# A change to a kernel

A Trainium2 kernel in Tile. Each change is traced through the code before it is run; then its result is given, and at the end why.

## The inputs

From the reference program:

~~~python
kernel_name = 'mk_perceiver_d1_seqx_r2_68bc5c'
~~~

The reference program's inputs, by name, type and shape:

~~~text
x: float32 [8, 64, 512]
ctx_1024: float32 [8, 1601, 512]
L0_xattn_W: float32 [512, 512]
L0_xattn_b: float32 [512]
L0_attn_wq: float32 [512, 1024]
L0_attn_wk: float32 [512, 1024]
L0_attn_wv: float32 [512, 1024]
L0_attn_wo: float32 [1024, 512]
L0_attn_proj: float32 [64, 64]
L0_attn_w1: float32 [512, 2048]
L0_attn_b1: float32 [2048]
L0_attn_w2: float32 [2048, 512]
L0_attn_b2: float32 [512]
L0_attn_g1: float32 [512]
L0_attn_beta1: float32 [512]
L0_attn_g2: float32 [512]
L0_attn_beta2: float32 [512]
L0_ffn_w_router: float32 [512, 8]
L0_ffn_w0: float32 [8, 512, 1024]
L0_ffn_w1: float32 [8, 512, 1024]
L0_ffn_wo: float32 [8, 1024, 512]
~~~

## The kernel

This version passes the check below. Parts that the changes do not touch are left out, as marked.

~~~python
from contextlib import ExitStack
import concourse.bass as bass
import concourse.tile as tile
from concourse import mybir
from concourse.masks import make_identity
from concourse._compat import with_exitstack
F32 = mybir.dt.float32
AF = mybir.ActivationFunctionType
ALU = mybir.AluOpType
AX = mybir.AxisListType
P = 128
B, S, D = 8, 64, 512
LK = 1601
NT = B * S // P
KC = D // P
GK = 512
NG = LK // GK
TAIL = LK - NG * GK
SW = -(-LK // 4)
WIDTHS = [min(SW, LK - SW * g) for g in range(4)]
H, DH = 16, 64
FF = 2048
NE, FE = 8, 1024
NQ = 4
FQ = FE // NQ
R = P // NQ
LN_EPS = 1e-5
RING = 13
AHEAD = 6
@with_exitstack
def perceiver_kernel(
    ctx: ExitStack,
    tc: tile.TileContext,
    x: bass.AP,
    context: bass.AP,
    context_t: bass.AP,
    xw: bass.AP,
    xw_t: bass.AP,
    xb: bass.AP,
    wq: bass.AP,
    wk: bass.AP,
    wv: bass.AP,
    wo: bass.AP,
    proj: bass.AP,
    w1: bass.AP,
    b1: bass.AP,
# ... lines 47 to 56 left out
):
    nc = tc.nc
    const = ctx.enter_context(tc.tile_pool(name="const", bufs=1))
    resid = ctx.enter_context(tc.tile_pool(name="resid", bufs=1))
    ring = ctx.enter_context(tc.tile_pool(name="ring", bufs=RING))
    tails = ctx.enter_context(tc.tile_pool(name="tails", bufs=4))
    small = ctx.enter_context(tc.tile_pool(name="small", bufs=2))
    banks = ctx.enter_context(ExitStack())
    ps = banks.enter_context(tc.tile_pool(name="ps", bufs=4, space=bass.MemoryType.PSUM))
    dram = ctx.enter_context(tc.tile_pool(name="dram", bufs=1, space=bass.MemoryType.DRAM))
    mn_dram = dram.tile([B * S, D], F32, name="mn_dram")
    def mm_bank(name):
        return ps.tile([P, 512], F32, tag="mm", name=name)
    def acc_bank(name):
        return ps.tile([P, 512], F32, tag="acc", name=name)
    xs = resid.tile([P, NT, D], F32, name="xs")
# ... lines 73 to 75 left out
    streamed, order, issued = {}, [], [0]
    def stream(key, src):
        order.append((key, src))
    def stream_transposed(t):
        for g, width in enumerate(WIDTHS):
            for h in range(2):
                src = context_t[2 * t + h, D * SW * g : D * (SW * g + width)]
                stream(("ctxT", t, g, h), src.rearrange("(p c k) -> p c k", p=P, c=KC))
# ... lines 84 to 93 left out
    def by_rows(w, r):
        return w[r * 512 : (r + 1) * 512, :].rearrange("(c p) n -> p c n", p=P)
    def by_cols(w, n):
        return w[:, n * 512 : (n + 1) * 512].rearrange("(c p) n -> p c n", p=P)
# ... lines 98 to 113 left out
    def issue_to(n):
        while issued[0] < min(n, len(order)):
            key, src = order[issued[0]]
            name = "_".join(str(k) for k in key)
            if key[0] == "tail":
                t_ = tails.tile([P, D], F32, tag="tail", name=name)
                nc.sync.dma_start(t_[:TAIL, :], src)
            elif key[0] == "ctxT":
                t_ = ring.tile([P, 4, WIDTHS[key[2]]], F32, tag="ring", name=name)
                nc.sync.dma_start(t_, src)
            else:
                t_ = ring.tile([P, 4, 512], F32, tag="ring", name=name)
                nc.sync.dma_start(t_, src)
            streamed[key] = t_
            issued[0] += 1
    def need(*key):
        issue_to(place[key] + 1 + AHEAD)
        return streamed[key]
    ident = const.tile([P, P], F32, name="ident")
    make_identity(nc, ident)
    eps = const.tile([P, 1], F32, name="eps")
    nc.gpsimd.memset(eps, LN_EPS)
    xb_bc = const.tile([P, D], F32, name="xb_bc")
    nc.gpsimd.dma_start(xb_bc, xb.partition_broadcast(P))
    b2_bc = const.tile([P, D], F32, name="b2_bc")
    nc.gpsimd.dma_start(b2_bc, b2.partition_broadcast(P))
    def columns(v, n, name):
        c = const.tile([P, n], F32, name=name)
        nc.gpsimd.dma_start(c, v.rearrange("(c p) -> p c", p=P))
        return c
# ... lines 144 to 148 left out
    router = const.tile([P, KC, NE], F32, name="router")
    nc.gpsimd.dma_start(router, w_router.rearrange("(c p) e -> p c e", p=P))
    proj2 = const.tile([P, P], F32, name="proj2")
# ... lines 152 to 154 left out
    mask = const.tile([P, P], F32, name="mask")
# ... lines 156 to 161 left out
        base=0,
        pattern=[[1, P]],
        channel_multiplier=-1,
    )
    nc.gpsimd.memset(mask[0:S, S:P], 0.0)
    enum = const.tile([P, NE], F32, name="enum")
    for e in range(NE):
        nc.gpsimd.memset(enum[:, e : e + 1], float(e - NE))
    ones = const.tile([P, P], F32, name="ones")
    nc.gpsimd.memset(ones, 1.0)
    earlier = const.tile([P, P], F32, name="earlier")
# ... lines 173 to 177 left out
        base=0,
        pattern=[[1, P]],
        channel_multiplier=-1,
    )
    slot = const.tile([P, B * S], F32, name="slot")
    nc.gpsimd.iota(
        slot, pattern=[[1, B * S]], base=1, channel_multiplier=0, allow_small_or_imprecise_dtypes=True
    )
    token = const.tile([P, NT], F32, name="token")
    nc.gpsimd.iota(
        token, pattern=[[P, NT]], base=1, channel_multiplier=1, allow_small_or_imprecise_dtypes=True
    )
    spare = const.tile([P, 1], F32, name="spare")
    nc.gpsimd.iota(
        spare, pattern=[[0, 1]], base=B * S, channel_multiplier=1, allow_small_or_imprecise_dtypes=True
    )
    fold = const.tile([P, R], F32, name="fold")
    nc.gpsimd.tensor_tensor(fold, ident[:, 0:R], ident[:, R : 2 * R], ALU.add)
    for q in range(2, NQ):
        nc.gpsimd.tensor_tensor(fold, fold, ident[:, q * R : (q + 1) * R], ALU.add)
    zero = const.tile([P, D], F32, name="zero")
    nc.gpsimd.memset(zero, 0.0)
    nc.gpsimd.dma_start(out[B * S :, :], zero)
    turn = [0]
    def evacuate(dst, src):
        turn[0] += 1
        if turn[0] % 2:
            nc.vector.tensor_copy(dst, src)
        else:
            nc.scalar.copy(dst, src)
    def layernorm(dst, src, name):
        mv = small.tile([P, NT, 2], F32, tag="mv", name=f"mv_{name}")
        for t in range(NT):
            st = small.tile([P, 6], F32, tag="st", name=f"st_{name}_{t}")
            nc.vector.bn_stats(st, src[:, t, :])
            nc.vector.bn_aggr(mv[:, t, :], st)
        std = small.tile([P, NT], F32, tag="std", name=f"std_{name}")
        nc.scalar.activation(std, mv[:, :, 1], AF.Sqrt, bias=eps)
        rstd = small.tile([P, NT], F32, tag="rstd", name=f"rstd_{name}")
        nc.vector.reciprocal(rstd, std)
        for t in range(NT):
            nc.vector.tensor_scalar(
                dst[:, t, :], src[:, t, :], mv[:, t, 0:1], rstd[:, t : t + 1], ALU.subtract, ALU.mult
            )
    def transposed(dst, src, name, scale=None, shift=None):
        for c in range(KC):
            bank = mm_bank(f"tr_{name}_{c}")
            for t in range(NT):
                nc.tensor.transpose(bank[:, t * P : (t + 1) * P], src[:, t, c * P : (c + 1) * P], ident)
            if scale is None:
                evacuate(dst[:, c, :], bank)
            else:
                nc.vector.tensor_scalar(
                    dst[:, c, :], bank, scale[:, c : c + 1], shift[:, c : c + 1], ALU.mult, ALU.add
                )
    with (
        tc.tile_pool(name="xa", bufs=1) as xa,
        tc.tile_pool(name="xa2", bufs=2) as xa2,
    ):
        w_sb = xa.tile([P, KC, D], F32, tag="w", name="w_sb")
        nc.sync.dma_start(w_sb, xw.rearrange("(c p) h -> p c h", p=P))
        issue_to(AHEAD)
        pn = xa.tile([P, NT, D], F32, tag="pn", name="pn")
        layernorm(pn, xs, "p")
        pb = xa.tile([P, NT], F32, name="pb")
        for t in range(NT):
            prod = xa2.tile([P, D], F32, tag="tmp", name=f"pb_{t}")
# ... lines 245 to 247 left out
        p_t = xa.tile([P, KC, B * S], F32, tag="pT", name="p_t")
        transposed(p_t, pn, "p")
        pw_t = xa.tile([P, KC, B * S], F32, tag="pn", name="pw_t")
# ... lines 251 to 261 left out
        w_t = xa.tile([P, KC, D], F32, tag="pT", name="w_t")
# ... lines 263 to 279 left out
        def attend(t, scores):
            negmax = small.tile([P, 1], F32, tag="negmax", name=f"negmax_{t}")
            nc.vector.tensor_reduce(negmax, scores, AX.X, ALU.max, negate=True)
            rowsum = small.tile([P, 1], F32, tag="rowsum", name=f"rowsum_{t}")
            nc.scalar.activation(scores, scores, AF.Exp, bias=negmax, accum_out=rowsum)
            rinv = small.tile([P, 1], F32, tag="rinv", name=f"rinv_{t}")
            nc.vector.reciprocal(rinv, rowsum)
            yield
            e_t = xa.tile([P, 4 * NG + 1, P], F32, tag="w", name=f"eT_{t}")
# ... lines 289 to 317 left out
            av_sb = xa2.tile([P, D], F32, tag="tmp", name=f"av_sb_{t}")
# ... lines 319 to 322 left out
            av_t = xa2.tile([P, KC, P], F32, tag="avT", name=f"avT_{t}")
# ... lines 324 to 327 left out
            o_sb = xa2.tile([P, D], F32, tag="tmp", name=f"o_sb_{t}")
# ... lines 329 to 332 left out
        for t in range(NT):
            scores = xa2.tile([P, LK], F32, tag="scores", name=f"scores_{t}")
# ... lines 335 to 341 left out
    with (
        tc.tile_pool(name="la", bufs=1) as la,
        tc.tile_pool(name="la2", bufs=2) as la2,
    ):
        xin = la.tile([P, NT, D], F32, name="xin")
        layernorm(xin, xs, "xin")
        hn = la.tile([P, NT, D], F32, tag="aT", name="hn")
        layernorm(hn, xin, "h")
        h_t = la.tile([P, KC, B * S], F32, tag="hT", name="h_t")
        transposed(h_t, hn, "h", g1_c, beta1_c)
        v_sb = la.tile([P, NT, H, DH + 1], F32, tag="v", name="v_sb")
# ... lines 353 to 368 left out
        a_t = la.tile([P, H * DH // P, B * S], F32, tag="aT", name="a_t")
        def features(j, which):
# ... lines 371 to 380 left out
            lin = la2.tile([P, B * S], F32, tag="lin", name=f"lin_{which}_{j}")
# ... lines 382 to 384 left out
            ex = la2.tile([P, B * S], F32, tag="ex", name=f"ex_{which}_{j}")
            nc.vector.tensor_scalar_min(ex, pr, 0.0)
            nc.scalar.activation(ex, ex, AF.Exp)
            phi = la2.tile([P, B * S], F32, tag=f"phi_{which}", name=f"phi_{which}_{j}")
            nc.vector.scalar_tensor_tensor(phi, pr, 0.0, ex, ALU.max, ALU.add)
            return phi
        def heads(j, q, k):
            at = la2.tile([P, NT, P], F32, tag="at", name=f"at_{j}")
            masked = []
            for r in range(2):
# ... lines 395 to 399 left out
                m = la2.tile([P, NT, P], F32, tag="masked", name=f"masked_{j}_{r}")
# ... lines 401 to 407 left out
            for r in range(2):
# ... lines 409 to 414 left out
                den = small.tile([P, NT], F32, tag="den", name=f"den_{j}_{r}")
                nc.vector.tensor_scalar_add(den, num[:, :, DH], 1e-6)
                rden = small.tile([P, NT], F32, tag="rden", name=f"rden_{j}_{r}")
# ... lines 418 to 428 left out
        before = None
# ... lines 430 to 448 left out
        h2n = la.tile([P, NT, D], F32, tag="aT", name="h2n")
        layernorm(h2n, xin, "h2")
        h2_t = la.tile([P, KC, B * S], F32, tag="hT", name="h2_t")
# ... lines 452 to 455 left out
        acc = [acc_bank(f"mlp_{t}") for t in range(NT)]
        def mlp_out(f, hid):
            w = need("w2", f // 4)
            for t in range(NT):
                nc.tensor.matmul(
                    acc[t],
                    hid[:, t * P : (t + 1) * P],
                    w[:, f % 4, :],
                    start=(f == 0),
                    stop=(f == FF // P - 1),
                )
        before = None
        for f in range(FF // P):
# ... lines 469 to 478 left out
            hid = la2.tile([P, B * S], F32, tag="lin", name=f"hid_sb_{f}")
# ... lines 480 to 486 left out
    with (
        tc.tile_pool(name="moe", bufs=1) as moe,
        tc.tile_pool(name="moe2", bufs=2) as moe2,
    ):
        mn = moe.tile([P, NT, D], F32, name="mn")
# ... lines 492 to 495 left out
        m_t = moe.tile([P, KC, B * S], F32, name="m_t")
        transposed(m_t, mn, "m")
        bank = mm_bank("router")
# ... lines 499 to 507 left out
        logits = moe.tile([P, NT, NE], F32, name="logits")
        nc.vector.tensor_copy(logits.rearrange("p t e -> p (t e)"), bank[:, : NT * NE])
        full = [P, NT, NE]
        enum_bc = enum[:, None, :].to_broadcast(full)
        def largest(values, name):
            top = moe.tile([P, NT], F32, name=f"top_{name}")
            nc.vector.tensor_reduce(top, values, AX.X, ALU.max)
            which = moe.tile(full, F32, name=f"which_{name}")
            nc.vector.tensor_tensor(which, values, top[:, :, None].to_broadcast(full), ALU.is_equal)
            nc.vector.tensor_tensor(which, which, enum_bc, ALU.mult)
            first = moe.tile([P, NT], F32, name=f"first_{name}")
            nc.vector.tensor_reduce(first, which, AX.X, ALU.min)
            onehot = moe.tile(full, F32, name=f"onehot_{name}")
            nc.vector.tensor_tensor(onehot, enum_bc, first[:, :, None].to_broadcast(full), ALU.is_equal)
            return top, onehot
        top1, hot1 = largest(logits, "1")
        rest = moe.tile(full, F32, name="rest")
        nc.vector.scalar_tensor_tensor(rest, hot1, -3.0e38, logits, ALU.mult, ALU.add)
        top2, hot2 = largest(rest, "2")
        e2 = moe.tile([P, NT], F32, name="e2")
        nc.vector.tensor_tensor(e2, top2, top1, ALU.subtract)
        nc.scalar.activation(e2, e2, AF.Exp)
        r1 = moe.tile([P, NT], F32, name="r1")
        nc.vector.tensor_scalar_add(r1, e2, 1.0)
        nc.vector.reciprocal(r1, r1)
        nc.vector.tensor_tensor(e2, e2, r1, ALU.mult)
        gating = moe.tile(full, F32, name="gating")
        nc.vector.tensor_tensor(gating, hot1, r1[:, :, None].to_broadcast(full), ALU.mult)
        hot2g = moe.tile(full, F32, name="hot2g")
        nc.vector.tensor_tensor(hot2g, hot2, e2[:, :, None].to_broadcast(full), ALU.mult)
        nc.vector.tensor_tensor(gating, gating, hot2g, ALU.add)
        member = moe.tile(full, F32, name="member")
        nc.vector.tensor_tensor(member, hot1, hot2, ALU.add)
        bank = mm_bank("ranks")
        for t in range(1, NT):
# ... lines 543 to 550 left out
        nc.tensor.matmul(
# ... lines 552 to 554 left out
            start=False,
            stop=True,
            skip_group_check=True,
        )
        rank = moe.tile(full, F32, name="rank")
        flat = "p t e -> p (t e)"
        nc.vector.scalar_tensor_tensor(
            rank.rearrange(flat), bank[:, : NT * NE], 1.0, member.rearrange(flat), ALU.add, ALU.mult
        )
        bank2 = mm_bank("counts")
        for t in range(NT):
            nc.tensor.matmul(
                bank2[:, :NE], ones, member[:, t, :], start=(t == 0), stop=(t == NT - 1)
            )
        counts = moe.tile([1, NE], mybir.dt.int32, name="counts")
        nc.vector.tensor_copy(counts, bank2[0:1, :NE])
        info = moe.tile([P, NT, NE, 2], F32, name="info")
        nc.vector.tensor_copy(info[:, :, :, 0], token[:, :, None].to_broadcast(full))
        nc.vector.tensor_copy(info[:, :, :, 1], gating)
        _, n_of = nc.values_load_multi_w_load_instructions(
            counts,
            min_val=0,
            max_val=B * S,
            skip_runtime_bounds_check_because="a count of the tokens' one-hot rows, at most one per token",
        )
        banks.close()
        pse = ctx.enter_context(tc.tile_pool(name="pse", bufs=1, space=bass.MemoryType.PSUM))
        def side_bank(side, name):
            return pse.tile([P, 512], F32, tag=f"mm{side}", bufs=3 - side, name=name)
        def y_bank(side, name):
            return pse.tile([P, 512], F32, tag=f"y{side}", name=name)
        def slots_of(pairs, name, kind=None, side="w"):
            n = len(pairs)
            kind = kind or name
            onehots = []
            for e, i in pairs:
                onehot = moe2.tile([P, NT, P], F32, tag="onehot", bufs=4, name=f"onehot_{e}_{i}")
                nc.vector.tensor_tensor(
                    onehot,
                    slot[:, i * P : (i + 1) * P][:, None, :].to_broadcast([P, NT, P]),
                    rank[:, :, e : e + 1].to_broadcast([P, NT, P]),
                    ALU.is_equal,
                )
                onehots.append(onehot)
            bank = y_bank(side, f"who_{name}")
            for k, (e, i) in enumerate(pairs):
                for t in range(NT):
                    nc.tensor.matmul(
                        bank[:, 2 * k : 2 * k + 2],
                        onehots[k][:, t, :],
                        info[:, t, e, :],
                        start=(t == 0),
                        stop=(t == NT - 1),
                    )
            who = moe2.tile([P, n, 2], F32, tag=f"who_{kind}", bufs=1, name=f"who_{name}")
            nc.vector.tensor_copy(who.rearrange("p n two -> p (n two)"), bank[:, : 2 * n])
            src = moe2.tile([P, n], mybir.dt.uint32, tag=f"src_{kind}", bufs=1, name=f"src_{name}")
            nc.vector.tensor_scalar(src, who[:, :, 0], 1.0, 0.0, ALU.subtract, ALU.max)
            none = moe2.tile([P, n], F32, tag=f"none_{kind}", bufs=1, name=f"none_{name}")
            nc.vector.tensor_scalar(none, who[:, :, 0], 0.0, None, ALU.is_equal)
            dst = moe2.tile([P, n], mybir.dt.uint32, tag=f"dst_{kind}", bufs=1, name=f"dst_{name}")
            nc.vector.scalar_tensor_tensor(dst, none, spare, src, ALU.mult, ALU.add)
            for k, pair in enumerate(pairs):
                slots[pair] = (src[:, k : k + 1], dst[:, k : k + 1], who[:, k, 1:2])
        slots, fetched, turned = {}, {}, {}
        def fetch(e, i, tag="xg"):
            xg = moe2.tile([P, D], F32, tag=tag, bufs=6 if tag == "xg" else 1, name=f"xg_{e}_{i}")
            nc.gpsimd.indirect_dma_start(
                out=xg,
                out_offset=None,
                in_=mn_dram,
                in_offset=bass.IndirectOffsetOnAxis(ap=slots[e, i][0], axis=0),
                bounds_check=B * S - 1,
                oob_is_err=True,
            )
            fetched[e, i] = xg
        def turn_tile(e, i, tag=None):
            xg = fetched[e, i]
            bank = y_bank("w", f"xgt_{e}_{i}") if tag is None else side_bank(1, f"xgt_{e}_{i}")
            for c in range(KC):
                nc.tensor.transpose(bank[:, c * P : (c + 1) * P], xg[:, c * P : (c + 1) * P], ident)
            xg_t = moe2.tile([P, KC, P], F32, tag=tag or f"xgT{i}", name=f"xgT_{e}_{i}")
            evacuate(xg_t.rearrange("p c q -> p (c q)"), bank)
            turned[e, i] = xg_t
        def gated(side, bank, name):
            act = moe2.tile([P, FQ], F32, tag=f"act{side}", name=f"act_{name}")
            nc.scalar.activation(act, bank[:, :FQ], AF.Silu)
            hid = moe2.tile([P, FQ], F32, tag=f"mid{side}", name=f"mid_{name}")
            nc.vector.tensor_tensor(hid, bank[:, FQ:], act, ALU.mult)
            return hid
        def hidden_t(side, hid, name):
            bank = side_bank(side, f"ht_{name}")
            for j in range(2):
                nc.tensor.transpose(bank[:, j * P : (j + 1) * P], hid[:, j * P : (j + 1) * P], ident)
            h_t = moe2.tile([P, 2, P], F32, tag=f"hidT{side}", name=f"hidT_{name}")
            evacuate(h_t.rearrange("p j q -> p (j q)"), bank[:, : 2 * P])
            return h_t
        def add_rows(e, i, y, n, side):
            _, dst, gate = slots[e, i]
            y_sb = moe2.tile([P, D], F32, tag=f"ysb{side}", bufs=2 - side, name=f"y_sb_{e}_{i}")
            nc.scalar.activation(y_sb[:n, :], y[:n, :], AF.Copy, scale=gate[:n, :])
            nc.gpsimd.indirect_dma_start(
                out=out,
                out_offset=bass.IndirectOffsetOnAxis(ap=dst[:n, :], axis=0),
                in_=y_sb[:n, :],
                in_offset=None,
                bounds_check=B * S + P - 1,
                oob_is_err=True,
                compute_op=ALU.add,
            )
        def whole_tile(e, i, side, between=None):
            nm = f"{e}_{i}"
            xg_t = turned[e, i]
            def up(q):
                w = need("e_up", e, q)
                bank = side_bank(side, f"up_{nm}_{q}")
                for c in range(KC):
                    nc.tensor.matmul(
                        bank, xg_t[:, c, :], w[:, c, :], start=(c == 0), stop=(c == KC - 1)
                    )
                return gated(side, bank, f"{nm}_{q}")
            def down(q, h_t):
                w = need("e_wo", e, q // 2)
                for j in range(2):
                    nc.tensor.matmul(
                        y, h_t[:, j, :], w[:, 2 * (q % 2) + j, :], start=(q + j == 0), stop=(q + j == NQ)
                    )
            hid0 = up(0)
            hid1 = up(1)
            h_t0 = hidden_t(side, hid0, f"{nm}_0")
            hid2 = up(2)
            y = y_bank(side, f"y_{nm}")
            down(0, h_t0)
            h_t1 = hidden_t(side, hid1, f"{nm}_1")
            hid3 = up(3)
            h_t2 = hidden_t(side, hid2, f"{nm}_2")
            down(1, h_t1)
            if between is not None:
                between()
            h_t3 = hidden_t(side, hid3, f"{nm}_3")
            down(2, h_t2)
            down(3, h_t3)
            add_rows(e, i, y, P, side)
        def part_tile(e, groups):
            xg_t = turned[e, 1]
            y = y_bank(1, f"y_{e}_1_{groups}")
            def up(g):
                nm = f"{e}_1_{groups}_{g}"
                bank = side_bank(1, f"up_{nm}")
                for c in range(KC):
                    for q in range(NQ):
                        nc.tensor.matmul(
                            bank[q * R : (q + 1) * R, :],
                            xg_t[:, c, g * R : (g + 1) * R],
                            need("e_up", e, q)[:, c, :],
                            start=(c == 0),
                            stop=(c == KC - 1),
                        )
                return gated(1, bank, nm)
            def down(g, hid):
                nm = f"{e}_1_{groups}_{g}"
                h_t = hidden_t(1, hid, nm)
                bank = side_bank(1, f"yq_{nm}")
                for j in range(2):
                    for q in range(NQ):
                        nc.tensor.matmul(
                            bank[q * R : (q + 1) * R, :],
                            h_t[:, j, q * R : (q + 1) * R],
                            need("e_wo", e, q // 2)[:, 2 * (q % 2) + j, :],
                            start=(j == 0),
                            stop=(j == 1),
                        )
                parts = moe2.tile([P, D], F32, tag="parts", name=f"parts_{nm}")
                evacuate(parts, bank)
                return parts
            hid = [up(g) for g in range(groups)]
            parts = [down(g, hid[g]) for g in range(groups)]
            for g in range(groups):
                nc.tensor.matmul(y[g * R : (g + 1) * R, :], fold, parts[g], start=True, stop=True)
            add_rows(e, 1, y, groups * R, 1)
        def overflow(e):
            with tc.If(n_of[e] > P):
                with tc.If(n_of[e] > P + 2 * R) as many:
                    whole_tile(e, 1, 1)
                    for i in range(2, NT):
                        with tc.If(n_of[e] > i * P):
                            slots_of([(e, i)], f"more_{e}_{i}", "more", 1)
                            fetch(e, i, tag="xgmore")
                            turn_tile(e, i, tag="xgTmore")
                            whole_tile(e, i, 1)
                with many.Else():
                    with tc.If(n_of[e] > P + R) as two:
                        part_tile(e, 2)
                    with two.Else():
                        part_tile(e, 1)
        batches = [[(0, 0)], [(1, 0), (0, 1), (2, 0), (1, 1)]]
        batches.append([(e, i) for e in range(NE) for i in range(2) if e + i > 2])
        with tc.manual_schedule(engines={mybir.EngineType.PE}):
            for k in range(2):
                slots_of(batches[k], str(k))
                for pair in batches[k]:
                    fetch(*pair)
            turn_tile(0, 0)
            for e in range(NE):
                def between(e=e):
                    turn_tile(e, 1)
                    if e + 1 < NE:
                        turn_tile(e + 1, 0)
                    if e == 0:
                        slots_of(batches[2], "2")
                for q in range(NQ):
                    need("e_up", e, q)
                for n in range(2):
                    need("e_wo", e, n)
                whole_tile(e, 0, 0, between)
                for pair in [(e + 3, 0), (e + 2, 1)]:
                    if pair in slots and pair not in fetched:
                        fetch(*pair)
                overflow(e)
_INS = [
# ... lines 775 to 797 left out
_OUTS = [((B * S + P, D), "float32")]
def kernel(**inputs):
# ... lines 800 to 808 left out
    parts = []
# ... lines 810 to 814 left out
    up = [
        _np.asarray(inputs[f"L0_ffn_w{i}"]).reshape(NE, KC, P, NQ, FQ).transpose(0, 3, 2, 1, 4)
        for i in range(2)
    ]
# ... lines 819 to 821 left out
    for name in _INS:
        a = _np.ascontiguousarray(inputs[name])
        arrays[f"in_{name}_dram"] = a
        args.append(
            nc.dram_tensor(f"in_{name}_dram", a.shape, _mybir.dt.from_np(a.dtype), kind="ExternalInput").ap()
        )
    for i, (shape, dtype) in enumerate(_OUTS):
        dt = _mybir.dt.from_np(_np.dtype(dtype))
        args.append(nc.dram_tensor(f"out_{i}_dram", shape, dt, kind="ExternalOutput").ap())
# ... lines 831 to 835 left out
~~~

## The check

Each version is built for the chip and then run in the instruction-level simulator with its race detector on. The run must end, and the outputs must be finite and agree with the reference within bounds. A version can fail by a data race, a semaphore race, a deadlock, NaN or inf, wrong values, a read of memory that it has not written, or a refusal by the build. The simulator fills memory that was never written with NaN and refuses most reads of bytes that still belong to an earlier tile. Tile gives a tile its slot at its first write; tiles of one tag take their slots in the order in which the code first writes them, while other ready work may be reordered; a deadlock over slots is found when the kernel is built. The race detector takes semaphore waits and drains, with what follows from them, as order. Queue order serves between TensorE's matmuls and transposes, except in the row-tile case below; on another engine it does not order a compute instruction's write after an earlier compute instruction's read, whatever the distance. It also counts as data races, when nothing orders them, two engines on one PSUM bank and 32-partition quadrant, reads included; two matmuls from different row tiles of one tiling mode into one bank and quadrant; and two Pool instructions in which different Q7 cores both read or both write the same 16 partitions, the cores being counted from each operand's start partition. A wait on an engine's compute instruction covers its earlier compute instructions. Most reads of SBUF or PSUM bytes last written under another tensor's name are refused, padding included.

## Change 1, to the kernel above

~~~diff
--- before.py
+++ after.py
@@ -24,6 +24,8 @@
 NQ = 4
 FQ = FE // NQ
 R = P // NQ
+NI = B * S // P
+NBIG = 7
 LN_EPS = 1e-5
 RING = 13
 AHEAD = 6
@@ -198,6 +200,24 @@
     zero = const.tile([P, D], F32, name="zero")
     nc.gpsimd.memset(zero, 0.0)
     nc.gpsimd.dma_start(out[B * S :, :], zero)
+    table = dram.tile([P, NE * NI, 2], F32, name="table")
+    nc.gpsimd.dma_start(table.rearrange("p k two -> p (k two)"), zero[:, : NE * NI * 2])
+    number = const.tile([1, NE, NI - 1], F32, name="number")
+    nc.gpsimd.iota(
+        number,
+        pattern=[[NI, NE], [1, NI - 1]],
+        base=1,
+        channel_multiplier=0,
+        allow_small_or_imprecise_dtypes=True,
+    )
+    which_e = const.tile([1, NE, NI - 1], F32, name="which_e")
+    nc.gpsimd.iota(
+        which_e,
+        pattern=[[1, NE], [0, NI - 1]],
+        base=0,
+        channel_multiplier=0,
+        allow_small_or_imprecise_dtypes=True,
+    )
     turn = [0]
     def evacuate(dst, src):
         turn[0] += 1
@@ -519,11 +539,11 @@
             nc.vector.tensor_reduce(first, which, AX.X, ALU.min)
             onehot = moe.tile(full, F32, name=f"onehot_{name}")
             nc.vector.tensor_tensor(onehot, enum_bc, first[:, :, None].to_broadcast(full), ALU.is_equal)
-            return top, onehot
-        top1, hot1 = largest(logits, "1")
+            return top, onehot, first
+        top1, hot1, first1 = largest(logits, "1")
         rest = moe.tile(full, F32, name="rest")
         nc.vector.scalar_tensor_tensor(rest, hot1, -3.0e38, logits, ALU.mult, ALU.add)
-        top2, hot2 = largest(rest, "2")
+        top2, hot2, first2 = largest(rest, "2")
         e2 = moe.tile([P, NT], F32, name="e2")
         nc.vector.tensor_tensor(e2, top2, top1, ALU.subtract)
         nc.scalar.activation(e2, e2, AF.Exp)
@@ -566,76 +586,72 @@
             nc.tensor.matmul(
                 bank2[:, :NE], ones, member[:, t, :], start=(t == 0), stop=(t == NT - 1)
             )
-        counts = moe.tile([1, NE], mybir.dt.int32, name="counts")
-        nc.vector.tensor_copy(counts, bank2[0:1, :NE])
         info = moe.tile([P, NT, NE, 2], F32, name="info")
         nc.vector.tensor_copy(info[:, :, :, 0], token[:, :, None].to_broadcast(full))
         nc.vector.tensor_copy(info[:, :, :, 1], gating)
-        _, n_of = nc.values_load_multi_w_load_instructions(
-            counts,
-            min_val=0,
-            max_val=B * S,
-            skip_runtime_bounds_check_because="a count of the tokens' one-hot rows, at most one per token",
-        )
+        count = moe.tile([1, NE], F32, name="count")
+        nc.vector.tensor_copy(count, bank2[0:1, :NE])
         banks.close()
         pse = ctx.enter_context(tc.tile_pool(name="pse", bufs=1, space=bass.MemoryType.PSUM))
         def side_bank(side, name):
             return pse.tile([P, 512], F32, tag=f"mm{side}", bufs=3 - side, name=name)
         def y_bank(side, name):
             return pse.tile([P, 512], F32, tag=f"y{side}", name=name)
-        def slots_of(pairs, name, kind=None, side="w"):
+        slots, fetched, turned = {}, {}, {}
+        def places(who, n, kind):
+            src = moe2.tile([P, n], mybir.dt.uint32, tag=f"src_{kind}", name=f"src_{kind}")
+            nc.vector.tensor_scalar(src, who, 1.0, 0.0, ALU.subtract, ALU.max)
+            none = moe2.tile([P, n], F32, tag=f"none_{kind}", name=f"none_{kind}")
+            nc.vector.tensor_scalar(none, who, 0.0, None, ALU.is_equal)
+            dst = moe2.tile([P, n], mybir.dt.uint32, tag=f"dst_{kind}", name=f"dst_{kind}")
+            nc.vector.scalar_tensor_tensor(dst, none, spare, src, ALU.mult, ALU.add)
+            return src, dst
+        def find(pairs, name):
             n = len(pairs)
-            kind = kind or name
-            onehots = []
-            for e, i in pairs:
-                onehot = moe2.tile([P, NT, P], F32, tag="onehot", bufs=4, name=f"onehot_{e}_{i}")
+            bank = y_bank("w", f"who_{name}")
+            for k, (e, i) in enumerate(pairs):
+                onehot = moe2.tile([P, NT, P], F32, tag="onehot", name=f"onehot_{e}_{i}")
                 nc.vector.tensor_tensor(
                     onehot,
                     slot[:, i * P : (i + 1) * P][:, None, :].to_broadcast([P, NT, P]),
                     rank[:, :, e : e + 1].to_broadcast([P, NT, P]),
                     ALU.is_equal,
                 )
-                onehots.append(onehot)
-            bank = y_bank(side, f"who_{name}")
-            for k, (e, i) in enumerate(pairs):
                 for t in range(NT):
                     nc.tensor.matmul(
                         bank[:, 2 * k : 2 * k + 2],
-                        onehots[k][:, t, :],
+                        onehot[:, t, :],
                         info[:, t, e, :],
                         start=(t == 0),
                         stop=(t == NT - 1),
                     )
-            who = moe2.tile([P, n, 2], F32, tag=f"who_{kind}", bufs=1, name=f"who_{name}")
+            who = moe.tile([P, n, 2], F32, name=f"who_{name}")
             nc.vector.tensor_copy(who.rearrange("p n two -> p (n two)"), bank[:, : 2 * n])
-            src = moe2.tile([P, n], mybir.dt.uint32, tag=f"src_{kind}", bufs=1, name=f"src_{name}")
-            nc.vector.tensor_scalar(src, who[:, :, 0], 1.0, 0.0, ALU.subtract, ALU.max)
-            none = moe2.tile([P, n], F32, tag=f"none_{kind}", bufs=1, name=f"none_{name}")
-            nc.vector.tensor_scalar(none, who[:, :, 0], 0.0, None, ALU.is_equal)
-            dst = moe2.tile([P, n], mybir.dt.uint32, tag=f"dst_{kind}", bufs=1, name=f"dst_{name}")
-            nc.vector.scalar_tensor_tensor(dst, none, spare, src, ALU.mult, ALU.add)
+            src, dst = places(who[:, :, 0], n, name)
             for k, pair in enumerate(pairs):
                 slots[pair] = (src[:, k : k + 1], dst[:, k : k + 1], who[:, k, 1:2])
-        slots, fetched, turned = {}, {}, {}
-        def fetch(e, i, tag="xg"):
-            xg = moe2.tile([P, D], F32, tag=tag, bufs=6 if tag == "xg" else 1, name=f"xg_{e}_{i}")
+        def fetch(key, n=P):
+            tag = "xg" if n == P else "xg_part"
+            xg = moe2.tile([P, D], F32, tag=tag, bufs=4, name=f"xg_{key[0]}_{key[1]}")
             nc.gpsimd.indirect_dma_start(
-                out=xg,
+                out=xg[:n, :],
                 out_offset=None,
                 in_=mn_dram,
-                in_offset=bass.IndirectOffsetOnAxis(ap=slots[e, i][0], axis=0),
+                in_offset=bass.IndirectOffsetOnAxis(ap=slots[key][0][:n, :], axis=0),
                 bounds_check=B * S - 1,
                 oob_is_err=True,
             )
-            fetched[e, i] = xg
-        def turn_tile(e, i, tag=None):
-            xg = fetched[e, i]
-            bank = y_bank("w", f"xgt_{e}_{i}") if tag is None else side_bank(1, f"xgt_{e}_{i}")
+            fetched[key] = xg
+        def turn_tile(key, n=P):
+            xg = fetched[key]
+            bank = y_bank("w", f"xgt_{key[0]}_{key[1]}")
             for c in range(KC):
-                nc.tensor.transpose(bank[:, c * P : (c + 1) * P], xg[:, c * P : (c + 1) * P], ident)
-            xg_t = moe2.tile([P, KC, P], F32, tag=tag or f"xgT{i}", name=f"xgT_{e}_{i}")
-            evacuate(xg_t.rearrange("p c q -> p (c q)"), bank)
-            turned[e, i] = xg_t
+                nc.tensor.transpose(
+                    bank[:, c * n : (c + 1) * n], xg[:n, c * P : (c + 1) * P], ident[:n, :n]
+                )
+            xg_t = moe2.tile([P, KC, n], F32, tag=f"xgT{n}", name=f"xgT_{key[0]}_{key[1]}")
+            evacuate(xg_t.rearrange("p c q -> p (c q)"), bank[:, : KC * n])
+            turned[key] = xg_t
         def gated(side, bank, name):
             act = moe2.tile([P, FQ], F32, tag=f"act{side}", name=f"act_{name}")
             nc.scalar.activation(act, bank[:, :FQ], AF.Silu)
@@ -649,9 +665,9 @@
             h_t = moe2.tile([P, 2, P], F32, tag=f"hidT{side}", name=f"hidT_{name}")
             evacuate(h_t.rearrange("p j q -> p (j q)"), bank[:, : 2 * P])
             return h_t
-        def add_rows(e, i, y, n, side):
-            _, dst, gate = slots[e, i]
-            y_sb = moe2.tile([P, D], F32, tag=f"ysb{side}", bufs=2 - side, name=f"y_sb_{e}_{i}")
+        def add_rows(key, y, n, side):
+            _, dst, gate = slots[key]
+            y_sb = moe2.tile([P, D], F32, tag=f"ysb{side}", bufs=2 - side, name=f"y_sb_{key[0]}_{key[1]}")
             nc.scalar.activation(y_sb[:n, :], y[:n, :], AF.Copy, scale=gate[:n, :])
             nc.gpsimd.indirect_dma_start(
                 out=out,
@@ -662,115 +678,225 @@
                 oob_is_err=True,
                 compute_op=ALU.add,
             )
-        def whole_tile(e, i, side, between=None):
-            nm = f"{e}_{i}"
-            xg_t = turned[e, i]
+        def whole_tile(key, up_of, down_of, between):
+            nm = f"{key[0]}_{key[1]}"
+            xg_t = turned[key]
             def up(q):
-                w = need("e_up", e, q)
-                bank = side_bank(side, f"up_{nm}_{q}")
+                bank = side_bank(0, f"up_{nm}_{q}")
                 for c in range(KC):
                     nc.tensor.matmul(
-                        bank, xg_t[:, c, :], w[:, c, :], start=(c == 0), stop=(c == KC - 1)
+                        bank, xg_t[:, c, :], up_of[q][:, c, :], start=(c == 0), stop=(c == KC - 1)
                     )
-                return gated(side, bank, f"{nm}_{q}")
+                return gated(0, bank, f"{nm}_{q}")
             def down(q, h_t):
-                w = need("e_wo", e, q // 2)
+                w = down_of[q // 2]
                 for j in range(2):
                     nc.tensor.matmul(
                         y, h_t[:, j, :], w[:, 2 * (q % 2) + j, :], start=(q + j == 0), stop=(q + j == NQ)
                     )
             hid0 = up(0)
             hid1 = up(1)
-            h_t0 = hidden_t(side, hid0, f"{nm}_0")
+            h_t0 = hidden_t(0, hid0, f"{nm}_0")
             hid2 = up(2)
-            y = y_bank(side, f"y_{nm}")
+            y = y_bank(0, f"y_{nm}")
             down(0, h_t0)
-            h_t1 = hidden_t(side, hid1, f"{nm}_1")
+            h_t1 = hidden_t(0, hid1, f"{nm}_1")
+            between(0)
             hid3 = up(3)
-            h_t2 = hidden_t(side, hid2, f"{nm}_2")
+            h_t2 = hidden_t(0, hid2, f"{nm}_2")
             down(1, h_t1)
-            if between is not None:
-                between()
-            h_t3 = hidden_t(side, hid3, f"{nm}_3")
+            between(1)
+            h_t3 = hidden_t(0, hid3, f"{nm}_3")
             down(2, h_t2)
             down(3, h_t3)
-            add_rows(e, i, y, P, side)
-        def part_tile(e, groups):
+            add_rows(key, y, P, 0)
+        def group(e, up_of, down_of):
+            nm = f"{e}_1"
             xg_t = turned[e, 1]
-            y = y_bank(1, f"y_{e}_1_{groups}")
-            def up(g):
-                nm = f"{e}_1_{groups}_{g}"
-                bank = side_bank(1, f"up_{nm}")
-                for c in range(KC):
-                    for q in range(NQ):
-                        nc.tensor.matmul(
-                            bank[q * R : (q + 1) * R, :],
-                            xg_t[:, c, g * R : (g + 1) * R],
-                            need("e_up", e, q)[:, c, :],
-                            start=(c == 0),
-                            stop=(c == KC - 1),
+            bank = side_bank(1, f"up_{nm}")
+            for c in range(KC):
+                for q in range(NQ):
+                    nc.tensor.matmul(
+                        bank[q * R : (q + 1) * R, :],
+                        xg_t[:, c, :],
+                        up_of[q][:, c, :],
+                        start=(c == 0),
+                        stop=(c == KC - 1),
+                    )
+            h_t = hidden_t(1, gated(1, bank, nm), nm)
+            bank = side_bank(1, f"yq_{nm}")
+            for j in range(2):
+                for q in range(NQ):
+                    nc.tensor.matmul(
+                        bank[q * R : (q + 1) * R, :],
+                        h_t[:, j, q * R : (q + 1) * R],
+                        down_of[q // 2][:, 2 * (q % 2) + j, :],
+                        start=(j == 0),
+                        stop=(j == 1),
+                    )
+            parts = moe2.tile([P, D], F32, tag="parts", bufs=1, name=f"parts_{nm}")
+            evacuate(parts, bank)
+            y = y_bank(1, f"y_{nm}")
+            nc.tensor.matmul(y[:R, :], fold, parts, start=True, stop=True)
+            add_rows((e, 1), y, R, 1)
+        with tc.manual_schedule(engines={mybir.EngineType.PE}):
+            early = [(0, 0), (1, 0), (0, 1), (1, 1)]
+            find(early[:1], "0")
+            fetch(early[0])
+            find(early[1:], "1")
+            for e, i in early[1:]:
+                fetch((e, i), R if i else P)
+            for k, (hot, first, share) in enumerate([(hot1, first1, r1), (hot2, first2, e2)]):
+                mine = moe.tile(full, F32, name=f"mine_{k}")
+                nc.vector.tensor_tensor(mine, hot, rank, ALU.mult)
+                r = moe.tile([P, NT], F32, name=f"rank_{k}")
+                nc.vector.tensor_reduce(r, mine, AX.X, ALU.add)
+                over = moe.tile([P, NT], F32, name=f"over_{k}")
+                nc.vector.tensor_scalar(over, r, float(P), None, ALU.is_gt)
+                for i in range(2, NI):
+                    nc.vector.scalar_tensor_tensor(over, r, float(i * P), over, ALU.is_gt, ALU.add)
+                at = moe.tile([P, NT], F32, name=f"at_{k}")
+                nc.vector.tensor_scalar(at, r, 32.0, 4.0 * NE - 32.0, ALU.mult, ALU.add)
+                nc.vector.scalar_tensor_tensor(at, first, 4.0, at, ALU.mult, ALU.add)
+                spot = moe.tile([P, NT], mybir.dt.uint32, name=f"spot_{k}")
+                nc.vector.scalar_tensor_tensor(
+                    spot, over, float(1 - P * NE * NI), at, ALU.mult, ALU.add
+                )
+                what = moe.tile([P, NT, 2], F32, name=f"what_{k}")
+                nc.vector.tensor_copy(what[:, :, 0], token)
+                nc.vector.tensor_copy(what[:, :, 1], share)
+                for t in range(NT):
+                    nc.gpsimd.indirect_dma_start(
+                        out=table.rearrange("p k two -> (p k) two"),
+                        out_offset=bass.IndirectOffsetOnAxis(ap=spot[:, t : t + 1], axis=0),
+                        in_=what[:, t, :],
+                        in_offset=None,
+                        bounds_check=P * NE * NI - 1,
+                        oob_is_err=True,
+                    )
+            late = moe.tile([P, NE, NI, 2], F32, name="late")
+            nc.gpsimd.dma_start(late.rearrange("p e i two -> p (e i two)"), table.rearrange("p k two -> p (k two)"))
+            late_src, late_dst = places(
+                late[:, :, :, 0].rearrange("p e i -> p (e i)"), NE * NI, "late"
+            )
+            for e in range(2, NE):
+                for i in range(2):
+                    k = NI * e + i
+                    slots[e, i] = (late_src[:, k : k + 1], late_dst[:, k : k + 1], late[:, e, i, 1:2])
+            few = moe.tile([1, NE], F32, name="few")
+            nc.vector.tensor_scalar(few, count, float(P + R), None, ALU.is_gt)
+            more = moe.tile([1, NE, NI - 1], F32, name="more")
+            nc.vector.tensor_copy(more[:, :, 0], few)
+            for i in range(2, NI):
+                nc.vector.tensor_scalar(more[:, :, i - 1], count, float(i * P), None, ALU.is_gt)
+            nc.vector.scalar_tensor_tensor(few, count, float(P), few, ALU.is_gt, ALU.subtract)
+            nmore = NE * (NI - 1)
+            flat = "o e i -> o (e i)"
+            sums, step = more.rearrange(flat), 1
+            while step < nmore:
+                new = moe.tile([1, nmore], F32, name=f"sums_{step}")
+                nc.vector.tensor_copy(new[:, :step], sums[:, :step])
+                nc.vector.tensor_tensor(new[:, step:], sums[:, step:], sums[:, : nmore - step], ALU.add)
+                sums, step = new, 2 * step
+            by_big = [1, NBIG, nmore]
+            picked = moe.tile(by_big, F32, name="picked")
+            nc.vector.tensor_tensor(
+                picked,
+                slot[0:1, :NBIG][:, :, None].to_broadcast(by_big),
+                sums[:, None, :].to_broadcast(by_big),
+                ALU.is_equal,
+            )
+            nc.vector.tensor_tensor(
+                picked, picked, more.rearrange(flat)[:, None, :].to_broadcast(by_big), ALU.mult
+            )
+            numbers = moe.tile([1, 2 * NBIG], F32, name="numbers")
+            for k, values in enumerate([number, which_e]):
+                found = moe.tile(by_big, F32, name=f"found_{k}")
+                nc.vector.tensor_tensor(
+                    found, picked, values.rearrange(flat)[:, None, :].to_broadcast(by_big), ALU.mult
+                )
+                nc.vector.tensor_reduce(numbers[:, k * NBIG : (k + 1) * NBIG], found, AX.X, ALU.add)
+            control = moe.tile([1, NE + 1 + 2 * NBIG], mybir.dt.int32, name="control")
+            nc.vector.tensor_copy(control[:, :NE], few)
+            nc.vector.tensor_copy(control[:, NE : NE + 1], sums[:, nmore - 1 :])
+            nc.vector.tensor_copy(control[:, NE + 1 :], numbers)
+            counted = "sums of comparisons of the experts' counts of tokens"
+            _, control_of = nc.values_load_multi_w_load_instructions(
+                control[:, : NE + 1], min_val=0, max_val=NBIG, skip_runtime_bounds_check_because=counted
+            )
+            few_of, big = control_of[:NE], control_of[NE]
+            sp = (mybir.EngineType.SP,)
+            _, place_of = nc.values_load_multi_w_load_instructions(
+                control[:, NE + 1 : NE + 1 + NBIG],
+                engines=sp,
+                min_val=0,
+                max_val=NE * NI - 1,
+                skip_runtime_bounds_check_because=counted,
+            )
+            _, expert_of = nc.values_load_multi_w_load_instructions(
+                control[:, NE + 1 + NBIG :],
+                engines=sp,
+                min_val=0,
+                max_val=NE - 1,
+                skip_runtime_bounds_check_because=counted,
+            )
+            def prepare_big(j):
+                key = ("big", j)
+                pairs = moe2.tile([P, 2], F32, tag="pairs", name=f"pairs_{j}")
+                nc.sync.dma_start(pairs, table[:, bass.ds(place_of[j], 1), :].rearrange("p o two -> p (o two)"))
+                src, dst = places(pairs[:, 0:1], 1, "big")
+                slots[key] = (src, dst, pairs[:, 1:2])
+                fetch(key)
+            def big_tile(j):
+                key = ("big", j)
+                tiles = {}
+                e = bass.ds(expert_of[j], 1)
+                for q in range(NQ):
+                    tiles["up", q] = ring.tile([P, 4, 512], F32, tag="ring", name=f"big_up_{j}_{q}")
+                    nc.sync.dma_start(tiles["up", q], e_up[e, q].rearrange("o p c n -> p (o c) n"))
+                    if q % 2:
+                        n = q // 2
+                        tiles["wo", n] = ring.tile([P, 4, 512], F32, tag="ring", name=f"big_wo_{j}_{n}")
+                        nc.sync.dma_start(
+                            tiles["wo", n],
+                            e_wo[e, n * 512 : (n + 1) * 512, :].rearrange("o (c p) n -> p (o c) n", p=P),
                         )
-                return gated(1, bank, nm)
-            def down(g, hid):
-                nm = f"{e}_1_{groups}_{g}"
-                h_t = hidden_t(1, hid, nm)
-                bank = side_bank(1, f"yq_{nm}")
-                for j in range(2):
-                    for q in range(NQ):
-                        nc.tensor.matmul(
-                            bank[q * R : (q + 1) * R, :],
-                            h_t[:, j, q * R : (q + 1) * R],
-                            need("e_wo", e, q // 2)[:, 2 * (q % 2) + j, :],
-                            start=(j == 0),
-                            stop=(j == 1),
-                        )
-                parts = moe2.tile([P, D], F32, tag="parts", name=f"parts_{nm}")
-                evacuate(parts, bank)
-                return parts
-            hid = [up(g) for g in range(groups)]
-            parts = [down(g, hid[g]) for g in range(groups)]
-            for g in range(groups):
-                nc.tensor.matmul(y[g * R : (g + 1) * R, :], fold, parts[g], start=True, stop=True)
-            add_rows(e, 1, y, groups * R, 1)
-        def overflow(e):
-            with tc.If(n_of[e] > P):
-                with tc.If(n_of[e] > P + 2 * R) as many:
-                    whole_tile(e, 1, 1)
-                    for i in range(2, NT):
-                        with tc.If(n_of[e] > i * P):
-                            slots_of([(e, i)], f"more_{e}_{i}", "more", 1)
-                            fetch(e, i, tag="xgmore")
-                            turn_tile(e, i, tag="xgTmore")
-                            whole_tile(e, i, 1)
-                with many.Else():
-                    with tc.If(n_of[e] > P + R) as two:
-                        part_tile(e, 2)
-                    with two.Else():
-                        part_tile(e, 1)
-        batches = [[(0, 0)], [(1, 0), (0, 1), (2, 0), (1, 1)]]
-        batches.append([(e, i) for e in range(NE) for i in range(2) if e + i > 2])
-        with tc.manual_schedule(engines={mybir.EngineType.PE}):
-            for k in range(2):
-                slots_of(batches[k], str(k))
-                for pair in batches[k]:
-                    fetch(*pair)
-            turn_tile(0, 0)
+                def between(k):
+                    if k == 0 and j + 1 < NBIG:
+                        prepare_big(j + 1)
+                turn_tile(key)
+                whole_tile(
+                    key,
+                    [tiles["up", q] for q in range(NQ)],
+                    [tiles["wo", n] for n in range(2)],
+                    between,
+                )
+            turn_tile((0, 0))
             for e in range(NE):
-                def between(e=e):
-                    turn_tile(e, 1)
-                    if e + 1 < NE:
-                        turn_tile(e + 1, 0)
-                    if e == 0:
-                        slots_of(batches[2], "2")
-                for q in range(NQ):
-                    need("e_up", e, q)
-                for n in range(2):
-                    need("e_wo", e, n)
-                whole_tile(e, 0, 0, between)
-                for pair in [(e + 3, 0), (e + 2, 1)]:
-                    if pair in slots and pair not in fetched:
-                        fetch(*pair)
-                overflow(e)
+                def between(k, e=e):
+                    if k == 0:
+                        turn_tile((e, 1), R)
+                    elif e + 1 < NE:
+                        turn_tile((e + 1, 0))
+                up_of = [need("e_up", e, q) for q in range(NQ)]
+                down_of = [need("e_wo", e, n) for n in range(2)]
+                if e == 0:
+                    for pair in [(2, 0), (2, 1)]:
+                        fetch(pair, R if pair[1] else P)
+                whole_tile((e, 0), up_of, down_of, between)
+                if 0 < e < NE - 2:
+                    for i in range(2):
+                        fetch((e + 2, i), R if i else P)
+                if e == NE - 2:
+                    prepare_big(0)
+                with tc.If(few_of[e] > 0):
+                    group(e, up_of, down_of)
+            def all_big(j):
+                with tc.If(big > j):
+                    big_tile(j)
+                    if j + 1 < NBIG:
+                        all_big(j + 1)
+            all_big(0)
 _INS = [
     "x",
     "ctx_1024",
~~~

### Trace

1. Hunks in order.
- Constants `NI = 4`, `NBIG = 7`.
- New DRAM tile `table` [128, 32, 2], zeroed by a GpSimd DMA from `zero[:, :64]`; iotas `number`, `which_e` [1, 8, 3].
- `largest` also returns `first`.
- int32 `counts` and `n_of` give way to fp32 `count`. `slots_of` splits into `places` (tags `src_/none_/dst_{kind}`, 2 slots) and `find` (`onehot` 2 slots, bank `yw`). `fetch` takes n (tags `xg`, `xg_part`, 4 slots each). `turn_tile` takes n (tags `xgT128`, `xgT32`, 2 slots).
- `add_rows` is keyed.
- `whole_tile` is fixed to side 0 with two `between` calls; `group` replaces `part_tile`; new scatter into `table`, `late`, `control`, three register loads, `prepare_big`, `big_tile`, `all_big`.

2. PSUM: mm0 3, mm1 2, y0, y1, yw one each, total 8 banks. It fits exactly.

3. `find`: `onehot` k is written by VectorE and consumed by four matmuls before k+2 needs its slot. The groups in `bank[:, 2k:2k+2]` run one after another; a later `start` clears bits only, so finished columns keep their data.

4. Scatter index. `first` = e − 8, `r` = rank counted from 1, `over` = i. `at = 32r + 0 + 4(e−8)` = 32(r−1) + 4e. `spot = at + i(1 − 4096)` = 32(r−1−128i) + 4e + i. Trips: r=1, e=0 gives 0; r=129, e=3 gives 4096 + 12 − 4095 = 13 = row 0, k=13; r=512, e=7 gives 32·127 + 31 = 4095, the `bounds_check`. The values are right and each (e, r) is unique over all eight DMAs.

5. Could the eight scatters race on `table`? Each names the whole view `table.rearrange("p k two -> (p k) two")`, so Tile tracks write after write, including the zeroing DMA, and `late` reads after them. `zero` is read after its memset. Rows never scattered hold 0, so `none` = 1, `src` = 0, `dst` = `spare` (512 + p), gate 0. This closes on the zeroing line.

6. Coverage of tokens. `few` ends as (count>128) − (count>160); `more[:,:,0]` = count>160, then >256, >384. Counts sum to 1024. Seven big tiles: two experts at 512 give 6; six experts at 161 give 6; 257+257+161+161+161 = 997 gives 2+2+3 = 7; eight would need, for example, 385+385+161+161 = 1092 > 1024. `NBIG = 7` holds. The prefix sum runs steps 1, 2, 4, 8, 16 over 24 entries into fresh tiles. `number` = 1 + 4e + i', which is the table column 4e + i. For j ≥ big, `picked` is all 0 and `place_of[j]` = 0, a legal index whose fetch is unused.

7. Operand shapes. `turn_tile(key, 32)`: `xg[:32, 128c:…]` transposes to [128, 32] at columns 32c, with `ident[:32,:32]`; only the 32 gathered rows are read and `bank[:, :128]` is fully written. `group` writes `bank[32q:32q+32, :]`, four column tiles with K=128, distinct quadrants, each with its own `start`. `y[:R, :]` is written and only `y[:32]` is read. `late[:, :, :, 0]` merged over (e i) has uniform step 2. The small VectorE operations all start on partition 0.

8. Slots of `xg` (4). Write order: (0,0), (1,0), (2,0), then (3,0) after e=1, up to (7,0) after e=5, then big0. At most three are live, since (e+1,0) is turned at `between(1)` of e. `xg_part`: (0,1), (1,1), (2,1), then (e+2,1); (e,1) is read at `between(0)` of e outside any If. No cycle arises.

9. Slots of `xgT128` (2) and `xgT32` (2). (e+1,0) takes the slot of (e−1,0), fully read in trip e−1. (e+2,1) takes the slot of (e,1), whose only reader is inside `tc.If(few_of[e] > 0)`, which precedes it in PE order. In the passing code `turned[e, 1]` was also read inside `overflow`, so the release past an If is unchanged in kind; the PE order is what closes it.

10. Slots across the nested Ifs of `all_big`. `prepare_big(0)` writes `pairs_0`, `src_big`, `none_big`, `dst_big`, `xg_big_0` outside at e=6; `pairs_0`, `dst_big` and `xg_big_0` are read inside `If(big > 0)`. Within it, `between(0)` writes `pairs_1` and its companions in the second slot. Inside `If(big > 1)`, nested in the first, `prepare_big(2)` needs a third `pairs` and a third `dst_big`, with 2 slots. Is a slot free? `pairs_1` is live until `add_rows(big 1)`. `pairs_0` was last read by `add_rows(big 0)`, earlier in program order, but it was written outside `If(big > 0)`, which is scheduled as one unit and is still open. On the skipped path those readers never run, so its release has to stand after the whole block. The slot of `pairs_0` then cannot return while `prepare_big(2)` sits inside that block. `fetch(("big", 2))` and the rest of block 1 cannot be placed: a slot cycle. The same holds one level down: `pairs_1` is written in block 0 and read in block 1, inside which `pairs_3` is written. `dst_big` shows the same pattern, read by `add_rows` one level deeper than its write. `xg` with 4 slots: big0 to big3 each are held by an open block, so big4 (written in block 3) finds none free either.

11. Does the passing code contradict step 10? There, tiles allocated inside `overflow` used their own tags (`xgmore`, `xgTmore`, side 1, `ysb1`), written and read at one level, and never needed the slot of a tile written outside and read inside the same block. The `need` calls ahead of `whole_tile` kept ring allocation out of the Ifs too. The new nesting is the first place with this demand. How releases are placed around an If is not printed; the finding rests on the block being a discrete unit.

12. Ring tiles in `big_tile`: six per block, written and read at one level; expert 7's tiles are released after `If(few_of[7])`, which precedes `all_big`. 13 slots suffice. The shapes of `e_up` and `e_wo` and the stream order are in lines left out.

13. Other places. `place_of` and `expert_of` are loaded on SP only and used only in `nc.sync.dma_start`. Sixteen plus seven SP registers are a possible build limit that the printed lines do not settle. SBUF shrinks by two `onehot` slots (4 KiB) and `xgmore`, among others, and grows by two `xg`-size slots (4 KiB) and small tiles. Accumulating DMAs into `out` all name the whole tensor and are ordered by Tile.

14. Weighing. Index arithmetic, coverage and PSUM use close. The slot demand of step 10 does not depend on data, since all seven nested blocks are traced at build time, so a deadlock over the `pairs`/`dst_big` slots found in the build ranks first. A refusal over registers or register-indexed DMAs is possible and ranks second. If releases may occur inside the open block, the version would pass, the riskiest access then being `late` reading `table`, closed by the zeroing DMA. The forecast is a slot deadlock at build.

Verdict before the run: it deadlocks (chance of passing: 36 in 100).

### Result

The version deadlocked.

~~~text
DeadlockException: Deadlock detected!
Tile xg_big_2_3514 (needed by I-3446, BassTileConditionalBlock from kernel.py::895) is waiting for a slot of tag 'xg' of pool 'moe2' (bufs=4); only 2 of that tag's slots are held (by xg_big_0_3173, xg_big_1_3412), but this control-flow block can't start until as many are free as its body uses.
If the tiles on a line above must be live at the same time, raise bufs= for their tag or give some of them another tag.
  line 957, in kernel: with _tile.TileContext(nc) as tc:
~~~

## Trying a fix

Step 10 already found this. The message names `xg`: `xg_big_0` and `xg_big_1` hold two of four slots, and the block cannot start for `xg_big_2`. All `NBIG` = 7 prepared tiles overlap through the nesting; `xg`, `pairs`, `src_big` and `dst_big` each need seven slots.

~~~diff
--- before.py
+++ after.py
@@ -600,9 +600,10 @@
         slots, fetched, turned = {}, {}, {}
         def places(who, n, kind):
-            src = moe2.tile([P, n], mybir.dt.uint32, tag=f"src_{kind}", name=f"src_{kind}")
+            bufs = NBIG if kind == "big" else 1
+            src = moe2.tile([P, n], mybir.dt.uint32, tag=f"src_{kind}", bufs=bufs, name=f"src_{kind}")
             nc.vector.tensor_scalar(src, who, 1.0, 0.0, ALU.subtract, ALU.max)
-            none = moe2.tile([P, n], F32, tag=f"none_{kind}", name=f"none_{kind}")
+            none = moe2.tile([P, n], F32, tag=f"none_{kind}", bufs=bufs, name=f"none_{kind}")
             nc.vector.tensor_scalar(none, who, 0.0, None, ALU.is_equal)
-            dst = moe2.tile([P, n], mybir.dt.uint32, tag=f"dst_{kind}", name=f"dst_{kind}")
+            dst = moe2.tile([P, n], mybir.dt.uint32, tag=f"dst_{kind}", bufs=bufs, name=f"dst_{kind}")
             nc.vector.scalar_tensor_tensor(dst, none, spare, src, ALU.mult, ALU.add)
             return src, dst
@@ -633,5 +634,6 @@
         def fetch(key, n=P):
             tag = "xg" if n == P else "xg_part"
-            xg = moe2.tile([P, D], F32, tag=tag, bufs=4, name=f"xg_{key[0]}_{key[1]}")
+            bufs = NBIG if n == P else 4
+            xg = moe2.tile([P, D], F32, tag=tag, bufs=bufs, name=f"xg_{key[0]}_{key[1]}")
             nc.gpsimd.indirect_dma_start(
                 out=xg[:n, :],
@@ -843,5 +845,5 @@
             def prepare_big(j):
                 key = ("big", j)
-                pairs = moe2.tile([P, 2], F32, tag="pairs", name=f"pairs_{j}")
+                pairs = moe2.tile([P, 2], F32, tag="pairs", bufs=NBIG, name=f"pairs_{j}")
                 nc.sync.dma_start(pairs, table[:, bass.ds(place_of[j], 1), :].rearrange("p o two -> p (o two)"))
                 src, dst = places(pairs[:, 0:1], 1, "big")
~~~

Seven slots cover `xg_big_0` to `xg_big_6` and their `pairs`, `src` and `dst` tiles, even if none is released before the outer block ends. Three more `xg` slots cost 6 KiB per partition, about what the change saved on `onehot`, `xgmore` and `xgTmore`, so SBUF should hold. Tiles used at one level keep their counts. Register loads and register-indexed DMAs, not reached before, remain the main risk. Chance of passing: 66 in 100.

The patched version passed the check.

The run confirms that the version builds and passes with seven slots; it was not run on a chip. The patch cures the fault and keeps the prefetch in `between(0)`, at the price of SBUF space. "each need seven slots" is not shown: the counts were raised together, no smaller one was tried, and the message named `xg` alone. The `pairs`, `src_big`, `none_big` and `dst_big` counts are not proven singly. "Tiles used at one level keep their counts" is not so: the `src_`, `none_` and `dst_` tags of the other kinds go from the pool's two slots to one, and `none_big`, written and read at one level, goes to seven. "about what the change saved" is too low: two `onehot` slots (4 KiB), `xgmore` (2 KiB) and two `xgTmore` slots (4 KiB) make 10 KiB.

## Why change 1 failed

The deciding rule comes from the message, which says of this block and the tag `xg` that it "can't start until as many are free as its body uses". A tile written outside a block and read inside keeps its slot meanwhile. The waiting block is likely `If(big > 1)`, whose nested body writes five `xg` tiles against two free slots. By dataflow at most two big `xg` tiles are live. Before the change, `xgmore` was written and read at one level.

On a chip. The build stops while the instructions are being ordered, so no program exists and nothing reaches a chip.

The trace in hindsight. Step 10 decided it, with the right mechanism but the wrong place for the tag that the message names; its premise, release only after the open block, was a guess that the held `xg_big_0` supports.

Step 10: "big4 (written in block 3) finds none free" puts the `xg` stall too late; it comes at `xg_big_2`, with two slots still free, because, as the message says of this block, it "can't start until as many are free as its body uses".

Step 14: "the `pairs`/`dst_big` slots" as first suspect is not borne out; the message names `xg`. A second stall there is likely but unreported, and the patched version gives those tags seven slots too.

Step 8: "No cycle arises" is false for `xg`; its count stops at big0 and leaves out the big tiles of the nested blocks.

Step 11: "used their own tags" is not so for `onehot`, which `slots_of` writes both inside and outside `overflow`; the conclusion does not depend on it.

Step 6 holds; the tightest eight-tile case is 385+385+257 = 1027.

The patched version keeps the register loads, `table` and ring use, which settles steps 5, 12 and 13 for the build, and in the simulator for the token counts that its inputs give. Step 12 rested on left-out shapes.

To carry over. When a change prefetches into a tile outside a `tc.If` that reads it, count that slot as held until the block closes. At each nested block's entry, for a tag whose tiles cross levels, compare the tag's free slots with the tiles its whole body, nested blocks included, writes; the patched version gives each such tag of the big tiles one slot for each of the seven.
